# Third exp buffer for the edge ELU pass, and reciprocal counts spread over all six steps of a turn

A Trainium2 kernel in raw Bass, reviewed for correctness before it was run.

## The reference

~~~python
import numpy as np
import jax
import jax.numpy as jnp
def _softmax(x, axis=-1):
    return jax.nn.softmax(x, axis=axis)
def _gelu(x):
    return jax.nn.gelu(x, approximate=True)
def _silu(x):
    return jax.nn.silu(x)
def _sigmoid(x):
    return jax.nn.sigmoid(x)
def _layernorm(x, axis=-1, eps=1e-05):
    m = jnp.mean(x, axis=axis, keepdims=True)
    v = jnp.var(x, axis=axis, keepdims=True)
    return (x - m) / jnp.sqrt(v + eps)
def _scatter_add(tgt, idx, src, axis=0):
    return tgt.at[idx].add(src)
def _segment_sum(src, seg, n):
    return jax.ops.segment_sum(src, seg, n)
kernel_name = 'mk_gnn_preln_d1_gnn_r8_573406'
def setup_inputs(seed: int=0):
    np.random.seed(seed)
    _w = jnp.asarray
    def _rec_inputs():
        import jax
        import jax.numpy as jnp
        _gk = jax.random.key(seed)
        x = -0.000202 + 1 * jax.random.normal(jax.random.fold_in(_gk, 1), (6250, 128), jnp.float32)
        src = jax.random.randint(jax.random.fold_in(_gk, 2), (200000,), 0, 6250, jnp.int32)
        dst = jnp.minimum((6250 * jax.random.uniform(jax.random.fold_in(_gk, 3), (200000,)) ** 2.0).astype(jnp.int32), 49999)
        _o = jnp.argsort(dst, stable=True)
        src = src[_o]
        dst = dst[_o]
        edge_attr_128 = -5.16925e-05 + 1.00005 * jax.random.normal(jax.random.fold_in(_gk, 12), (200000, 128), jnp.float32)
        return (x, src, dst, edge_attr_128)
    x, src, dst, edge_attr_128 = _rec_inputs()
    def _L0_gnn_setup():
        import jax, jax.numpy as jnp
        import numpy as np
        C = 128
        N_NODES = 6250
        N_EDGES = 100000
        BN_EPS = 1e-05
        def batchnorm(h, w, b):
            mu = jnp.mean(h, axis=0)
            var = jnp.mean((h - mu) ** 2, axis=0)
            return (h - mu) * jax.lax.rsqrt(var + BN_EPS) * w + b
        key = jax.random.key(seed)
        ks = jax.random.split(key, 10)
        lim1 = 1.0 / np.sqrt(2 * C)
        lim2 = 1.0 / np.sqrt(2 * C)
        return {'x': jax.random.normal(ks[0], (N_NODES, C), dtype=jnp.float32), 'edge_index': jax.random.randint(ks[1], (2, N_EDGES), 0, N_NODES), 'edge_attr': jax.random.normal(ks[2], (N_EDGES, C), dtype=jnp.float32), 'u': jax.random.normal(ks[3], (256, C), dtype=jnp.float32), 'batch': jax.random.randint(ks[4], (N_NODES,), 0, 256), 'w1': jax.random.uniform(ks[5], (C, 2 * C), jnp.float32, -lim1, lim1), 'b1': jax.random.uniform(ks[6], (C,), jnp.float32, -lim1, lim1), 'bn1_w': jnp.ones((C,), jnp.float32), 'bn1_b': jnp.zeros((C,), jnp.float32), 'w2': jax.random.uniform(ks[7], (C, 2 * C), jnp.float32, -lim2, lim2), 'b2': jax.random.uniform(ks[8], (C,), jnp.float32, -lim2, lim2), 'bn2_w': jnp.ones((C,), jnp.float32), 'bn2_b': jnp.zeros((C,), jnp.float32)}
    _L0_gnn_all = _L0_gnn_setup()
    _L0_gnn_in = {k: v for k, v in _L0_gnn_all.items() if k in ('u', 'w1', 'b1', 'bn1_w', 'bn1_b', 'w2', 'b2', 'bn2_w', 'bn2_b')}
    del _L0_gnn_all
    return {'x': x, 'src': src, 'dst': dst, 'edge_attr_128': edge_attr_128, 'L0_gnn_u': _L0_gnn_in['u'], 'L0_gnn_w1': _L0_gnn_in['w1'], 'L0_gnn_b1': _L0_gnn_in['b1'], 'L0_gnn_bn1_w': _L0_gnn_in['bn1_w'], 'L0_gnn_bn1_b': _L0_gnn_in['bn1_b'], 'L0_gnn_w2': _L0_gnn_in['w2'], 'L0_gnn_b2': _L0_gnn_in['b2'], 'L0_gnn_bn2_w': _L0_gnn_in['bn2_w'], 'L0_gnn_bn2_b': _L0_gnn_in['bn2_b']}
def reference(x, src, dst, edge_attr_128, L0_gnn_u, L0_gnn_w1, L0_gnn_b1, L0_gnn_bn1_w, L0_gnn_bn1_b, L0_gnn_w2, L0_gnn_b2, L0_gnn_bn2_w, L0_gnn_bn2_b):
    import jax
    import jax.numpy as jnp
    def _L0_gnn_ref(x, edge_index, edge_attr, u, batch, w1, b1, bn1_w, bn1_b, w2, b2, bn2_w, bn2_b):
        import jax, jax.numpy as jnp
        import numpy as np
        C = 128
        N_NODES = 6250
        N_EDGES = 100000
        BN_EPS = 1e-05
        def batchnorm(h, w, b):
            mu = jnp.mean(h, axis=0)
            var = jnp.mean((h - mu) ** 2, axis=0)
            return (h - mu) * jax.lax.rsqrt(var + BN_EPS) * w + b
        row, col = (edge_index[0], edge_index[1])
        n = x.shape[0]
        h = jnp.concatenate([x[row], edge_attr], axis=1)
        h = h @ w1.T + b1
        h = jax.nn.elu(batchnorm(h, bn1_w, bn1_b))
        s = jax.ops.segment_sum(h, col, num_segments=n)
        cnt = jax.ops.segment_sum(jnp.ones((h.shape[0],), h.dtype), col, num_segments=n)
        agg = s / jnp.maximum(cnt, 1.0)[:, None]
        out = jnp.concatenate([x, agg], axis=1) @ w2.T + b2
        return jax.nn.elu(batchnorm(out, bn2_w, bn2_b))
    edge_index = jnp.stack([src, dst])
    batch0 = jnp.zeros((6250,), jnp.int32)
    h = jnp.maximum(_layernorm(x, axis=-1), 0.0)
    x = x + _L0_gnn_ref(h, edge_index, edge_attr_128, L0_gnn_u, batch0, L0_gnn_w1, L0_gnn_b1, L0_gnn_bn1_w, L0_gnn_bn1_b, L0_gnn_w2, L0_gnn_b2, L0_gnn_bn2_w, L0_gnn_bn2_b)
    return x
_drawn_inputs = setup_inputs
def setup_inputs(seed=0):
    import zlib
    import numpy as np
    out = dict(_drawn_inputs(seed))
    spreads = {'L0_gnn_bn1_w': (1.0, 0.586),
     'L0_gnn_bn1_b': (0.0, 0.8),
     'L0_gnn_bn2_w': (1.0, 0.2),
     'L0_gnn_bn2_b': (0.0, 0.1)}
    factors = {'L0_gnn_b1': 8.0, 'L0_gnn_b2': 8.0}
    for name, (base, spread) in spreads.items():
        noise = np.random.default_rng([zlib.crc32(name.encode()), seed]).standard_normal(out[name].shape)
        drawn = base * np.exp(spread * noise) if base else spread * noise
        out[name] = jnp.asarray(drawn.astype(out[name].dtype))
    for name, factor in factors.items():
        out[name] = (out[name] * factor).astype(out[name].dtype)
    return out
~~~

## The kernel before

This version passed the check below.

Parts that the change does not touch are left out, as marked.

~~~python
from contextlib import ExitStack
import concourse.bass as bass
from concourse import mybir
F32 = mybir.dt.float32
BF16 = mybir.dt.bfloat16
I32 = mybir.dt.int32
U32 = mybir.dt.uint32
ALU = mybir.AluOpType
ACT = mybir.ActivationFunctionType
AX_X = mybir.AxisListType.X
ds = bass.ds
P = 128
K = 4
GE = P * K
U = 12
H = 3
CU = U // H
EB = 6
NPS = 3
PU = U // 2
WIN = 48
WARM = 96
BANK = 512
LN_EPS = 1e-5
BN_EPS = 1e-5
LT = 7
def wait(eng, sem, value):
    if isinstance(value, int) and value <= 0:
        return
    eng.wait_ge(sem, value)
def norm(it, s, unroll):
    return it + s // unroll, s % unroll
def exists(it):
    return not (isinstance(it, int) and it < 0)
def gnn_kernel(nc, x, src, dst, edge_attr, w1, b1, bn1_w, bn1_b, w2, b2, bn2_w, bn2_b, out):
    N, C = x.shape
    E = edge_attr.shape[0]
    assert C == P
    NT = -(-N // P)
    NP = NT * P
    N_LAST = N - (NT - 1) * P
    LTURNS = NT // LT
    assert LTURNS * LT == NT
    FULL = E // GE
    TURNS = FULL // U
    SHORT = FULL - TURNS * U
    assert TURNS >= 3 and SHORT == EB and FULL % H == 0
    TAIL_ROWS = (E - FULL * GE) // K
    assert 0 < TAIL_ROWS < P and FULL * GE + TAIL_ROWS * K == E
    GROUPS = FULL + 1
    BLK = -(-GROUPS // P)
    B_ROWS = FULL - (BLK - 1) * P
    TAIL_E = TAIL_ROWS * K
    TAIL = (TURNS, SHORT)
    CHUNKS = FULL // H
    SWIN = BANK
    NWIN = -(-N // SWIN)
    TABLE = max(NWIN * SWIN, N + WIN)
    COLS = -(-N // (TURNS - 1))
    assert COLS * (TURNS - 1) <= TABLE and COLS <= GROUPS * K
    CH = BANK
    CHF = N // CH
    U3 = 2
    TURNS3 = CHF // U3
    assert TURNS3 * U3 == CHF and TURNS3 >= 3
    CH_TAIL = N - CHF * CH
    assert CH_TAIL <= P
    p_dram = nc.dram_tensor("p_table", [NP, C], F32, kind="Internal").ap()
    z_dram = nc.dram_tensor("z_edges", [CHUNKS + 1, P, H * GE], F32, kind="Internal").ap()
    base_dram = nc.dram_tensor("base_row_dram", [BLK * P], I32, kind="Internal").ap()
    with ExitStack() as ctx:
        def sb(name, shape, dt=F32):
            return ctx.enter_context(nc.sbuf_tensor(name, shape, dt))
        def sem(name):
            return ctx.enter_context(nc.semaphore(name))
        ps = ctx.enter_context(nc.psum_tensor("ps", [P, 8, BANK], F32))
        ident = sb("ident", [P, P])
        ones_bf = sb("ones_bf", [P, P], BF16)
        minus_half = sb("minus_half", [P, LT])
        minus_one = sb("minus_one", [P, LT])
        ln_eps = sb("ln_eps", [P, LT])
# ... lines 82 to 88 left out
        hT = sb("hT", [P, NP])
        agg = sb("agg", [P, 2, TABLE])
        agg_flat = agg[:, :, :].rearrange("p a n -> p (a n)")
        src_idx = sb("src_idx", [P, GROUPS, K], I32)
        rel_dst = sb("rel_dst", [P, GROUPS, K])
        abs_dst = sb("abs_dst", [P, GROUPS, K])
        base_row = sb("base_row", [1, BLK * P], I32)
        flag = sb("flag", [1, 1], I32)
        IB = BLK * GE
        assert 5 * IB <= 2 * TABLE
        raw = [agg_flat[:, i * IB:(i + 1) * IB] for i in range(5)]
        src_raw = raw[0].bitcast(I32).rearrange("p (j e) -> p j e", j=BLK)
        dst_raw = raw[1].bitcast(I32).rearrange("p (j e) -> p j e", j=BLK)
        src_f, dst_f, rel_f = [r.rearrange("p (j e) -> p j e", j=BLK) for r in raw[2:5]]
        dmin = sb("dmin", [P, BLK])
        dmax = sb("dmax", [P, BLK])
        dspan = sb("dspan", [P, BLK])
        dspan1 = sb("dspan1", [P, 1])
        span_all = sb("span_all", [1, 1])
        base_i = sb("base_i", [P, BLK], I32)
        edge_buf = sb("edge_buf", [P, 2 * EB + U + 4, GE])
        e_buf = edge_buf[:, 0:EB, :]
        z_buf = edge_buf[:, EB:2 * EB, :]
        g_buf = edge_buf[:, 2 * EB:2 * EB + U, :]
        t_buf = edge_buf[:, 2 * EB + U:, :]
        zi_buf = edge_buf[:, 0:U, :]
        f_buf = g_buf[:, 0:6, :]
        m_buf = g_buf[:, 6:12, :]
        x_buf = t_buf
        idx_now = sb("idx_now", [P, U, K], I32)
        hot_bf = sb("hot_bf", [P, NPS, K, WIN], BF16)
        one_hot = sb("one_hot", [P, NPS, 2, K, WARM])
        win_sum = sb("win_sum", [P, 2, 2, WIN])
        stats = sb("stats", [P, GROUPS, 6])
        inverse = src_idx[:, :, :].rearrange("p g k -> p (g k)").bitcast(F32)[:, 0:COLS]
        bn_mv = sb("bn_mv", [P, 2])
        bn_k = sb("bn_k", [P, 5])
        stats2 = sb("stats2", [P, CHF + 1, 6])
        bn2_mv = sb("bn2_mv", [P, 2])
        bn2_k = sb("bn2_k", [P, 5])
        h_st = e_buf[:, 0:2, :].rearrange("p a b -> p (a b)")[:, 0:LT * P]
        hT_st = e_buf[:, 2:4, :].rearrange("p a b -> p (a b)")[:, 0:LT * P]
        p_st = e_buf[:, 4:6, :].rearrange("p a b -> p (a b)")[:, 0:LT * P]
        ln_st = g_buf[:, 0, 0:NT * 6].rearrange("p (t f) -> p t f", f=6)
        ln_mv = g_buf[:, 1, 0:NT * 2].rearrange("p (t f) -> p t f", f=2)
        rstd, ln_bias = [g_buf[:, 2, i * NT:(i + 1) * NT] for i in range(2)]
        x_cleared = sem("x_cleared")
        x_first = sem("x_first")
        x_second = sem("x_second")
        x_in = sem("x_in")
        w_in = sem("w_in")
        vec_in = sem("vec_in")
        idx_cleared = sem("idx_cleared")
        src_in = sem("src_in")
        dst_in = sem("dst_in")
        ident_zero = sem("ident_zero")
# ... lines 145 to 186 left out
        lin_ready = sem("lin_ready")
        elu_ready = sem("elu_ready")
        elu_turned = sem("elu_turned")
        elu_edges = sem("elu_edges")
# ... lines 191 to 204 left out
        slow_added = sem("slow_added")
        cnt_step = sem("cnt_step")
        ratio_ready = sem("ratio_ready")
        mean_ready = sem("mean_ready")
# ... lines 209 to 217 left out
        res_out = [sem(f"res_out{s}") for s in range(U3)]
        e_full = edge_attr[0:FULL * GE, :].rearrange("(g p k) c -> p g (k c)", p=P, k=K)
        e_tail = edge_attr[FULL * GE:E, :].rearrange("(p k) c -> p (k c)", k=K)
        out_full = out[0:CHF * CH, :].rearrange("(n t p) c -> p n t c", p=P, t=CH // P)
# ... lines 222 to 237 left out
        def load_indices(eng, raw_idx, ids, landed):
            b0 = (BLK - 1) * P * GE
            eng.dma_start(raw_idx[:, 0:BLK - 1, :], ids[0:b0].rearrange("(j g e) -> g j e", g=P, e=GE)).then_inc(landed, 16)
            eng.dma_start(raw_idx[0:B_ROWS, BLK - 1, :], ids[b0:FULL * GE].rearrange("(g e) -> g e", e=GE)).then_inc(landed, 16)
            eng.dma_start(raw_idx[B_ROWS:B_ROWS + 1, BLK - 1, 0:TAIL_E],
                          ids[FULL * GE:E].rearrange("(g e) -> g e", g=1)).then_inc(landed, 16)
            eng.dma_start(raw_idx[B_ROWS:B_ROWS + 1, BLK - 1, TAIL_E:GE],
                          ids[FULL * GE:FULL * GE + GE - TAIL_E].rearrange("(g e) -> g e", g=1)).then_inc(landed, 16)
        def node_chunks(eng, step):
            for s in range(U3):
                step(0, s, CH)
# ... lines 249 to 254 left out
        def _(sp):
# ... lines 256 to 277 left out
            def load_edges(it, c):
                n = count(it, c * H)
                half = c % 2
                wait(sp, e_turned, n - EB + H)
                sp.dma_start(e_buf[:, half * H:(half + 1) * H, :], e_full[:, ds(n, H), :]).then_inc(e_in[half], 16)
            def store_z(it, c):
                half = c % 2
                wait(sp, z_saved, count(it, c * H + H))
                sp.dma_start(z_dram[ds(it * CU + c, 1), :, :].rearrange("n p f -> (n p) f"),
                             z_buf[:, half * H:(half + 1) * H, :].rearrange("p a b -> p (a b)")).then_inc(z_out[half], 16)
            def turn_b(it, groups, base_step=False):
                for c in range(groups // H):
# ... lines 290 to 305 left out
            for c in range(n_tail - 2, n_tail):
                store_z(TURNS, c)
            sp.wait_ge(z_saved, GROUPS)
            sp.dma_start(z_dram[CHUNKS, :, 0:TAIL_E], z_buf[:, 0, 0:TAIL_E]).then_inc(z_out[0], 16)
            sp.wait_ge(e_turned, GROUPS)
            sp.wait_ge(z_out[0], 16 * (CHUNKS // 2 + 1))
            sp.wait_ge(z_out[1], 16 * (CHUNKS // 2))
            def load_z(it, c):
                if isinstance(it, int) and it == 0 and c == 2:
                    sp.wait_ge(z_counted, GROUPS)
                wait(sp, elu_ready, (it - 1) * PU + -(-(c * H + H) // 2))
                sp.dma_start(zi_buf[:, c * H:(c + 1) * H, :].rearrange("p a b -> p (a b)"),
                             z_dram[ds(it * CU + c, 1), :, :].rearrange("n p f -> (n p) f")).then_inc(z_in[c], 16)
# ... lines 319 to 323 left out
            with sp.If(wide < WIN):
                edge_turns(sp, turn_c)
                sp.wait_ge(elu_ready, (TURNS - 1) * PU + -(-(SHORT + 1) // 2))
                sp.dma_start(zi_buf[:, SHORT, 0:TAIL_E], z_dram[CHUNKS, :, 0:TAIL_E]).then_inc(z_in[SHORT // H], 16)
            with sp.Else():
                sp.wait_ge(z_counted, GROUPS)
                with sp.Fori(0, CHUNKS) as n:
                    for s in range(H):
                        sp.wait_ge(slow_elu, n * H + s + 1)
                        sp.dma_start(e_buf[:, 0, :], z_dram[ds(n, 1), :, s * GE:(s + 1) * GE].rearrange("n p f -> (n p) f")).then_inc(slow_in, 16)
                sp.wait_ge(slow_elu, FULL + 1)
                sp.dma_start(e_buf[:, 0, 0:TAIL_E], z_dram[CHUNKS, :, 0:TAIL_E]).then_inc(slow_in, 16)
# ... lines 336 to 347 left out
        def _(pool):
# ... lines 349 to 371 left out
            def take_indices(it, c, n):
                for s in range(c * H, c * H + H):
                    wait(pool, g_in[s], 16 * K * it)
                pool.tensor_copy(idx_now[:, c * H:c * H + n, :], src_idx[:, ds(count(it, c * H), n), :]).then_inc(idx_copied, 1)
            def gather(s, rows):
                for k in range(K):
# ... lines 378 to 382 left out
            def turn_b(it, groups):
                for c in range(groups // H):
                    pool.wait_ge(idx_copied, it * CU + c + 1)
                    wait(pool, z_ready, count(it - 1, c * H + H))
                    if isinstance(it, int) and it == TURNS and c == groups // H - 1:
                        take_indices(TURNS, c + 1, 1)
                    else:
                        take_indices(*norm(it, c + 1, CU), H)
                    for s in range(c * H, c * H + H):
# ... lines 392 to 402 left out
            pool.tensor_tensor(bn_k[:, 0:1], bn_k[:, 0:1], minus_half[:, 0:1], ALU.pow).then_inc(bn_root, 1)
            def line(it, q, groups, cols):
                m = it * PU + q
                for c in sorted({2 * q // H, (2 * q + groups - 1) // H}):
                    pool.wait_ge(z_in[c], 16 * (it + 1))
                wait(pool, elu_turned, m - NPS + 1)
            def line_now(it, q, groups, cols):
                f = q % NPS * 2
                pool.tensor_scalar(f_buf[:, f:f + 2, :].rearrange("p a b -> p (a b)")[:, 0:cols],
                                   zi_buf[:, 2 * q:2 * q + 2, :].rearrange("p a b -> p (a b)")[:, 0:cols],
                                   bn_k[:, 1:2], bn_k[:, 4:5], ALU.mult, ALU.add).then_inc(lin_ready, 1)
            def add_window(it, s):
                n = count(it, s)
                base = pool.value_load(base_row[0:1, ds(n, 1)], min_val=0, max_val=N - 1)
                wait(pool, win_copied, it * PU + s // 2 + 1)
                wait(pool, win_added, n)
                table = agg[:, 0, ds(base, WIN)]
                pool.tensor_tensor(table, table, win_sum[:, s // 2 % 2, s % 2, :], ALU.add).then_inc(win_added, 1)
            def turn_c(it, groups):
                for q in range(groups // 2):
                    after, slot = norm(it, q + 2, PU)
                    following = (after, slot, 2, 2 * GE)
                    if isinstance(it, int) and it == TURNS and slot == SHORT // 2:
                        following = (TURNS, slot, 1, TAIL_E)
                    ends = isinstance(it, int) and it == TURNS and slot > SHORT // 2
                    if not ends:
                        line(*following)
                    for s in range(2 * q - 4, 2 * q - 2):
                        before, slot = norm(it, s, U)
                        if exists(before):
                            add_window(before, slot)
                    if not ends:
                        line_now(*following)
            pool.wait_ge(flag_ready, 1)
            pool.wait_ge(base_in, 16)
            pool.wait_ge(bn1_ready, 1)
            wide = pool.value_load(flag[0:1, 0:1], min_val=0, max_val=N)
            with pool.If(wide < WIN):
                pool.wait_ge(z_ready, GROUPS)
                for q in range(2):
                    line(0, q, 2, 2 * GE)
                    line_now(0, q, 2, 2 * GE)
                edge_turns(pool, turn_c)
                for s in range(SHORT - 4, SHORT + 1):
                    add_window(*norm(TURNS, s, U))
                pool.wait_ge(win_added, GROUPS)
            with pool.Else():
                pool.wait_ge(slow_added, GROUPS * NWIN + 1)
            pool.wait_ge(cnt_step, 4 * (TURNS - 1))
            def ratio(it, s, cols):
                n = it * U3 + s
                cs = ds(n * CH, cols)
                wait(pool, mean_ready, n - 1)
                pool.tensor_tensor(z_buf[:, 4 + s, 0:cols], agg[:, 0, cs], agg[:, 1, cs], ALU.mult).then_inc(ratio_ready, 1)
            node_chunks(pool, ratio)
            pool.wait_ge(bn_step, 6)
            pool.tensor_scalar(bn2_k[:, 0:1], bn2_mv[:, 1:2], BN_EPS, None, ALU.add).then_inc(bn_root, 1)
            pool.wait_ge(bn_root, 3)
            pool.tensor_tensor(bn2_k[:, 0:1], bn2_k[:, 0:1], minus_half[:, 0:1], ALU.pow).then_inc(bn_root, 1)
        @block.tensor
        def _(pe):
            pe.wait_ge(consts_ready, 6)
            pe.wait_ge(w_in, 32)
            for i, w in enumerate((w1_sb, w2_sb)):
                for j in range(2):
                    last = pe.transpose(ps[:, 6, (2 * i + j) * C:(2 * i + j + 1) * C], w[:, j * C:(j + 1) * C], ident[:, :])
            last.then_inc(w_turned, 1)
            def turn_indices(what, ready, value, first):
                pe.wait_ge(ready, value)
                for n in range(first, first + BLK):
# ... lines 473 to 476 left out
                    for k in range(K):
                        last = pe.transpose(ps[:, 7 - n % 2, k * P:(k + 1) * P], what[:, n - first, k:GE:K], ident[:, :])
                    last.then_inc(idx_turned, 1)
            turn_indices(src_f, idx_float, 1, 0)
# ... lines 481 to 502 left out
            def turn_edges(it, s, rows):
                n = count(it, s)
                if s % H == 0:
                    pe.wait_ge(e_in[s // H % 2], 16 * (uses(it, s, EB) + 1))
                wait(pe, eT_ready, n - NPS + 1)
                for k in range(K):
                    last = pe.transpose(edge_bank[s % NPS][:, k * rows:(k + 1) * rows],
                                        e_buf[0:rows, s % EB, k * C:(k + 1) * C], ident[0:rows, 0:rows])
                last.then_inc(e_turned, 1)
            def product(it, s, rows):
                n = count(it, s)
                bank = z_bank[s % NPS]
                pe.wait_ge(eT_ready, n + 1)
                wait(pe, z_saved, n - NPS + 1)
                pe.matmul(bank[:, 0:K * rows], wT[:, 1, :], t_buf[:, s % NPS, 0:K * rows], start=True, stop=False)
                pe.wait_ge(g_in[s], 16 * K * (it + 1))
                for k in range(K):
# ... lines 520 to 522 left out
            def window_counts(it, s, rows):
# ... lines 524 to 526 left out
                for k in range(K):
                    last = pe.matmul(win_bank[s % 2][:, 0:WIN], ones_bf[0:rows, :], hot_bf[0:rows, s % NPS, k, :],
                                     start=(k == 0), stop=(k == K - 1))
                last.then_inc(cnt_ready, 1)
            def turn_b(it, groups):
                for s in range(groups):
                    if isinstance(it, int) and it == TURNS and s == groups - 1:
                        turn_edges(*TAIL, TAIL_ROWS)
                    else:
                        turn_edges(*norm(it, s + 1, U), P)
                    window_counts(it, s, P)
# ... lines 538 to 541 left out
            product(*TAIL, TAIL_ROWS)
            pe.wait_ge(z_saved, GROUPS)
            pe.wait_ge(cnt_added, GROUPS + 1)
            pair_bank = [ps[:, 2 * b:2 * b + 2, :] for b in range(2)]
            def turn_elu(it, q, groups, rows):
                m = it * PU + q
                f = q % NPS * 2
                pe.wait_ge(elu_ready, m + 1)
                wait(pe, elu_edges, m - 2 + 1)
                for g in range(groups):
# ... lines 552 to 578 left out
            with pe.Else():
                def slow_group(n, rows):
# ... lines 581 to 585 left out
                    with pe.Fori(0, NWIN) as w:
                        pe.wait_ge(slow_edges, n + 1)
                        step = n * NWIN + w
                        pe.wait_ge(slow_hot, step + 1)
                        pe.wait_ge(slow_added, step + 1)
                        hot = z_buf[0:rows, 2:2 + K, :]
                        for k in range(K):
# ... lines 593 to 601 left out
            def node_product(it, s, cols):
# ... lines 603 to 606 left out
                pe.matmul(edge_bank[s][:, 0:cols], wT[:, 2, :], hT[:, cs], start=True, stop=False)
                pe.matmul(edge_bank[s][:, 0:cols], wT[:, 3, :], t_buf[:, s, 0:cols], start=False, stop=True).then_inc(y_ready, 1)
            def turn_nodes(it, s, cols):
                n = it * U3 + s
                pe.wait_ge(yelu_ready, n + 1)
                wait(pe, res_ready, n - 1)
                for t in range(-(-cols // P)):
                    rows = min(P, cols - t * P)
                    last = pe.transpose(z_bank[s][0:rows, t * C:(t + 1) * C], g_buf[:, 2 + s, t * P:t * P + rows], ident[:, :])
                last.then_inc(yelu_turned, 1)
# ... lines 617 to 619 left out
        def _(act):
# ... lines 621 to 623 left out
            def keep_indices(kept, first):
                for n in range(first, first + BLK):
                    j = n - first
                    act.wait_ge(idx_turned, n + 1)
                    size = min(P, GROUPS - j * P)
                    act.activation(kept[:, j * P:j * P + size, :].rearrange("p g k -> p k g"),
                                   ps[:, 7 - n % 2, :].rearrange("p (k g) -> p k g", k=K)[:, :, 0:size], ACT.Copy).then_inc(idx_kept, 1)
            keep_indices(src_idx, 0)
            tr_bank = ps[:, 0:2, :].rearrange("p a b -> p (a b)")
            def rectify(it):
# ... lines 634 to 649 left out
            def keep_eT(it, s, rows):
                n = count(it, s)
                act.wait_ge(e_turned, n + 1)
                wait(act, z_ready, n - NPS + 1)
                act.activation(t_buf[:, s % NPS, 0:K * rows], edge_bank[s % NPS][:, 0:K * rows], ACT.Copy).then_inc(eT_ready, 1)
            def keep_z(it, s, rows):
                n = count(it, s)
                act.wait_ge(z_ready, n + 1)
                if s % H == 0:
                    wait(act, z_out[s // H % 2], 16 * uses(it, s, EB))
                wait(act, z_counted, n - EB + 1)
                act.activation(z_buf[:, s % EB, 0:K * rows], z_bank[s % NPS][:, 0:K * rows], ACT.Copy).then_inc(z_saved, 1)
            def turn_b(it, groups):
                for s in range(groups):
                    keep_eT(it, s, P)
                    before, slot = norm(it, s - 1, U)
                    if exists(before):
                        keep_z(before, slot, P)
            edge_turns(act, turn_b)
            keep_eT(*TAIL, TAIL_ROWS)
            keep_z(TURNS, SHORT - 1, P)
            keep_z(*TAIL, TAIL_ROWS)
            def exponent(it, q, groups, cols):
                m = it * PU + q
                for c in sorted({2 * q // H, (2 * q + groups - 1) // H}):
                    act.wait_ge(z_in[c], 16 * (it + 1))
                wait(act, elu_ready, m - 2 + 1)
                x = q % 2 * 2
                act.activation(x_buf[:, x:x + 2, :].rearrange("p a b -> p (a b)")[:, 0:cols],
                               zi_buf[:, 2 * q:2 * q + 2, :].rearrange("p a b -> p (a b)")[:, 0:cols], ACT.Exp,
                               bias=bn_k[:, 3:4], scale=bn_k[:, 1:2]).then_inc(exp_ready, 1)
            def keep_elu(it, q, groups, rows):
                m = it * PU + q
                act.wait_ge(elu_turned, m + 1)
                wait(act, win_ready, m - NPS + 1)
                f = q % NPS * 2
                b = q % 2 * 2
                act.activation(m_buf[0:rows, f:f + groups, :], ps[0:rows, b:b + groups, :], ACT.Copy).then_inc(elu_edges, 1)
            def turn_c(it, groups):
                for q in range(groups // 2):
                    if isinstance(it, int) and it == TURNS and q == SHORT // 2 - 1:
                        exponent(TURNS, SHORT // 2, 1, TAIL_E)
                    else:
                        exponent(*norm(it, q + 1, PU), 2, 2 * GE)
                    before, slot = norm(it, q - 1, PU)
                    if exists(before):
                        keep_elu(before, slot, 2, P)
            act.wait_ge(flag_ready, 1)
            wide = act.value_load(flag[0:1, 0:1], min_val=0, max_val=N)
            act.wait_ge(bn1_ready, 1)
            with act.If(wide < WIN):
                act.wait_ge(z_ready, GROUPS)
                exponent(0, 0, 2, 2 * GE)
                edge_turns(act, turn_c)
                keep_elu(TURNS, SHORT // 2 - 1, 2, P)
                keep_elu(TURNS, SHORT // 2, 1, TAIL_ROWS)
            with act.Else():
                def slow_group(n, rows):
                    act.wait_ge(slow_in, 16 * (n + 1))
                    act.activation(t_buf[:, 0, 0:K * rows], e_buf[:, 0, 0:K * rows], ACT.Exp,
                                   bias=bn_k[:, 3:4], scale=bn_k[:, 1:2]).then_inc(slow_exp, 1)
                    act.wait_ge(slow_turned, n + 2)
# ... lines 712 to 720 left out
            def node_exponent(it, s, cols):
                n = it * U3 + s
                wait(act, yelu_turned, n - 1)
                act.activation(t_buf[:, s, 0:cols], hT[:, ds(n * CH, cols)], ACT.Exp,
                               bias=bn2_k[:, 3:4], scale=bn2_k[:, 1:2]).then_inc(yexp_ready, 1)
                act.activation(g_buf[:, 2 + s, 0:cols], hT[:, ds(n * CH, cols)], ACT.Identity,
# ... lines 727 to 731 left out
        def _(dve):
# ... lines 733 to 753 left out
            AHEAD = 3
# ... lines 755 to 766 left out
            dve.wait_ge(idx_float, 2)
            dve.tensor_reduce(dmin[:, :], dst_f, AX_X, ALU.min).then_inc(dminmax, 1)
            dve.tensor_reduce(dmax[:, :], dst_f, AX_X, ALU.max).then_inc(dminmax, 1)
            dve.wait_ge(dminmax, 2)
# ... lines 771 to 795 left out
            def count_hot(it, s, rows):
                n = count(it, s)
                wait(dve, cnt_ready, n - NPS + 1)
                hot(hot_bf[0:rows, s % NPS, :, :], n, 1, rows).then_inc(cnt_hot, 1)
            def add_counts(it, s):
                n = count(it, s)
# ... lines 802 to 815 left out
            add_counts(TURNS, SHORT - 1)
            statistics(TURNS, SHORT - 1, P)
            add_counts(*TAIL)
            statistics(*TAIL, TAIL_ROWS)
            def bn_constants(mv, k, weight, bias, first, root):
                dve.wait_ge(bn_root, root)
                dve.tensor_tensor(k[:, 1:2], k[:, 0:1], weight, ALU.mult).then_inc(bn_step, 1)
                dve.wait_ge(bn_step, first + 1)
                dve.tensor_tensor(k[:, 2:3], mv[:, 0:1], k[:, 1:2], ALU.mult).then_inc(bn_step, 1)
                dve.wait_ge(bn_step, first + 2)
                dve.tensor_tensor(k[:, 3:4], bias, k[:, 2:3], ALU.subtract).then_inc(bn_step, 1)
                dve.wait_ge(bn_step, first + 3)
                dve.tensor_scalar(k[:, 4:5], k[:, 3:4], 1.0, None, ALU.add).then_inc(bn_step, 1)
                dve.wait_ge(bn_step, first + 4)
            dve.wait_ge(z_counted, GROUPS)
            dve.bn_aggr(bn_mv[:, :], stats[:, :, :].rearrange("p n f -> p (n f)")).then_inc(bn_step, 1)
            bn_constants(bn_mv, bn_k, vecs[:, 0:1], vecs[:, 1:2], 1, 2)
            dve.engine_nop().then_inc(bn1_ready, 1)
            def elu(it, q, cols):
                m = it * PU + q
                f = q % NPS * 2
                x = q % 2 * 2
                line = f_buf[:, f:f + 2, :].rearrange("p a b -> p (a b)")[:, 0:cols]
                dve.wait_ge(lin_ready, m + 1)
                dve.wait_ge(exp_ready, m + 1)
                dve.scalar_tensor_tensor(out=line, in0=x_buf[:, x:x + 2, :].rearrange("p a b -> p (a b)")[:, 0:cols],
                                         scalar=1.0, in1=line, op0=ALU.min, op1=ALU.max).then_inc(elu_ready, 1)
            def sum_hot(it, q, groups, rows):
                m = it * PU + q
                wait(dve, win_ready, m - NPS + 1)
                hot(one_hot[0:rows, q % NPS, 0:groups, :, 0:WIN].rearrange("p g k w -> p (g k) w"),
                    count(it, 2 * q), groups, rows).then_inc(hot_ready, 1)
            def copy_windows(it, q, groups):
                m = it * PU + q
                dve.wait_ge(win_ready, m + 1)
                wait(dve, win_added, 2 * (m - 1))
                b = 4 + q % 2 * 2
                dve.tensor_copy(win_sum[:, q % 2, 0:groups, :], ps[:, b:b + groups, 0:WIN]).then_inc(win_copied, 1)
            def invert_counts(n, step):
                now = agg[:, 1, ds(n * COLS, COLS)]
                if step > 0:
                    dve.wait_ge(cnt_step, 4 * n + step)
                if step == 0:
                    dve.tensor_scalar(inverse[:, :], now, 1.0, None, ALU.max).then_inc(cnt_step, 1)
                elif step < 3:
                    half = inverse[:, 0:COLS // 2] if step == 1 else inverse[:, COLS // 2:COLS]
                    dve.reciprocal(half, half).then_inc(cnt_step, 1)
                else:
                    dve.scalar_tensor_tensor(out=now, in0=now, scalar=1.0, in1=inverse[:, :], op0=ALU.min, op1=ALU.mult).then_inc(cnt_step, 1)
            def turn_c(it, groups):
                if not isinstance(it, int):
                    dve.wait_ge(cnt_added, GROUPS + 1)
                for q in range(groups // 2):
                    elu(it, q, 2 * GE)
                    before, slot = norm(it, q - 2, PU)
                    if exists(before):
                        copy_windows(before, slot, 2)
                    sum_hot(it, q, 2, P)
                    if not isinstance(it, int) and q < 4:
                        invert_counts(it - 1, q)
            wide = dve.value_load(flag[0:1, 0:1], min_val=0, max_val=N)
            with dve.If(wide < WIN):
                edge_turns(dve, turn_c)
                elu(TURNS, SHORT // 2, TAIL_E)
                copy_windows(TURNS, SHORT // 2 - 2, 2)
                sum_hot(TURNS, SHORT // 2, 1, TAIL_ROWS)
                copy_windows(TURNS, SHORT // 2 - 1, 2)
                copy_windows(TURNS, SHORT // 2, 1)
            with dve.Else():
                for ahead in (slow_elu, slow_turned, slow_win):
                    dve.engine_nop().then_inc(ahead, 1)
                dve.wait_ge(cnt_added, GROUPS + 1)
                dve.memset(agg[:, 1, :], 0.0).then_inc(slow_added, 1)
                dve.wait_ge(slow_added, 1)
                def slow_group(n, rows):
                    line = z_buf[:, 0, 0:K * rows]
                    now = one_hot[:, 0, 0, 0, 0:K]
                    dve.wait_ge(slow_in, 16 * (n + 1))
                    dve.wait_ge(slow_turned, n + 1)
                    dve.tensor_scalar(line, e_buf[:, 0, 0:K * rows], bn_k[:, 1:2], bn_k[:, 4:5], ALU.mult, ALU.add).then_inc(slow_lin, 1)
                    dve.wait_ge(slow_lin, n + 1)
                    dve.wait_ge(slow_exp, n + 1)
                    dve.scalar_tensor_tensor(out=line, in0=t_buf[:, 0, 0:K * rows], scalar=1.0, in1=line,
                                             op0=ALU.min, op1=ALU.max).then_inc(slow_elu, 1)
                    dve.tensor_copy(now, abs_dst[:, ds(n, 1), :].rearrange("p n k -> p (n k)")).then_inc(slow_dst, 1)
                    with dve.Fori(0, NWIN) as w:
                        step = n * NWIN + w
                        dve.wait_ge(slow_dst, n * (NWIN + 1) + w + 1)
                        dve.wait_ge(slow_win, step + 1)
                        for k in range(K):
                            last = dve.tensor_scalar(z_buf[:, 2 + k, :], iota[:, :], now[:, k:k + 1], None, ALU.is_equal)
                        last.then_inc(slow_hot, 1)
                        dve.wait_ge(slow_hot, step + 1)
                        dve.tensor_scalar(now, now, float(SWIN), None, ALU.subtract).then_inc(slow_dst, 1)
                        dve.wait_ge(slow_win, step + 2)
                        table = agg[:, :, ds(w * SWIN, SWIN)]
                        dve.tensor_tensor(table, table, ps[:, 6:8, :], ALU.add).then_inc(slow_added, 1)
                        dve.wait_ge(slow_added, step + 2)
                with dve.Fori(0, FULL) as n:
                    slow_group(n, P)
                slow_group(FULL, TAIL_ROWS)
                with dve.Fori(0, TURNS - 1) as n:
                    for step in range(4):
                        invert_counts(n, step)
            def mean(it, s, cols):
                n = it * U3 + s
                dve.wait_ge(ratio_ready, n + 1)
                wait(dve, y_ready, n - 1)
                dve.scalar_tensor_tensor(out=t_buf[:, s, 0:cols], in0=agg[:, 1, ds(n * CH, cols)], scalar=0.0,
                                         in1=z_buf[:, 4 + s, 0:cols], op0=ALU.is_gt, op1=ALU.subtract).then_inc(mean_ready, 1)
            def node_statistics(it, s, cols):
                n = it * U3 + s
                dve.wait_ge(y_kept, n + 1)
                dve.bn_stats(stats2[:, ds(n, 1), :].rearrange("p n f -> p (n f)"), hT[:, ds(n * CH, cols)]).then_inc(y_counted, 1)
            def node_elu(it, s, cols):
                n = it * U3 + s
                line = g_buf[:, 2 + s, 0:cols]
                dve.wait_ge(ylin_ready, n + 1)
                dve.wait_ge(yexp_ready, n + 1)
                dve.scalar_tensor_tensor(out=line, in0=t_buf[:, s, 0:cols], scalar=1.0, in1=line,
                                         op0=ALU.min, op1=ALU.max).then_inc(yelu_ready, 1)
            def residual(it, s, cols):
                n = it * U3 + s
                tiles = -(-cols // P)
                rows = min(P, cols)
                dve.wait_ge(yelu_turned, n + 1)
                wait(dve, res_out[s], 16 * it)
# ... lines 943 to 945 left out
            for first, second in ((mean, node_statistics), (node_elu, residual)):
# ... lines 947 to 957 left out
                if first is mean:
                    dve.wait_ge(y_counted, CHF + 1)
                    dve.bn_aggr(bn2_mv[:, :], stats2[:, :, :].rearrange("p n f -> p (n f)")).then_inc(bn_step, 1)
                    bn_constants(bn2_mv, bn2_k, vecs[:, 3:4], vecs[:, 4:5], 6, 4)
                    dve.engine_nop().then_inc(bn2_ready, 1)
_INS = ["x", "src", "dst", "edge_attr_128", "L0_gnn_w1", "L0_gnn_b1", "L0_gnn_bn1_w", "L0_gnn_bn1_b",
        "L0_gnn_w2", "L0_gnn_b2", "L0_gnn_bn2_w", "L0_gnn_bn2_b"]
def kernel(**inputs):
# ... lines 966 to 971 left out
    for name in _INS:
        a = _np.ascontiguousarray(inputs[name])
        arrays[f"in_{name}"] = a
        args.append(nc.dram_tensor(f"in_{name}", a.shape, _mybir.dt.from_np(a.dtype), kind="ExternalInput").ap())
    shape = inputs["x"].shape
    args.append(nc.dram_tensor("out_0", shape, _mybir.dt.float32, kind="ExternalOutput").ap())
# ... lines 978 to 981 left out
~~~

## The change

The edge ELU pass gets three exp buffers instead of two, so ScalarE can run further ahead of VectorE. The third buffer takes the first 1024 columns of the source-index table, which is idle once the gathers are done, and the count-inversion scratch moves behind it. The inversion of the edge counts is cut into six smaller pieces, one per step of a turn, so that no single step on VectorE carries a large reciprocal. `cnt_step` is renumbered with one initial increment, so every piece can wait on the piece before it.

~~~diff
--- before.py
+++ after.py
@@ -56,9 +56,9 @@
     SWIN = BANK
     NWIN = -(-N // SWIN)
     TABLE = max(NWIN * SWIN, N + WIN)
     COLS = -(-N // (TURNS - 1))
-    assert COLS * (TURNS - 1) <= TABLE and COLS <= GROUPS * K
+    assert COLS * (TURNS - 1) <= TABLE and 2 * GE + COLS <= GROUPS * K
     CH = BANK
     CHF = N // CH
     U3 = 2
     TURNS3 = CHF // U3
@@ -113,15 +113,16 @@
         t_buf = edge_buf[:, 2 * EB + U:, :]
         zi_buf = edge_buf[:, 0:U, :]
         f_buf = g_buf[:, 0:6, :]
         m_buf = g_buf[:, 6:12, :]
-        x_buf = t_buf
         idx_now = sb("idx_now", [P, U, K], I32)
         hot_bf = sb("hot_bf", [P, NPS, K, WIN], BF16)
         one_hot = sb("one_hot", [P, NPS, 2, K, WARM])
         win_sum = sb("win_sum", [P, 2, 2, WIN])
         stats = sb("stats", [P, GROUPS, 6])
-        inverse = src_idx[:, :, :].rearrange("p g k -> p (g k)").bitcast(F32)[:, 0:COLS]
+        src_space = src_idx[:, :, :].rearrange("p g k -> p (g k)").bitcast(F32)
+        x_buf = [t_buf[:, b:b + 2, :].rearrange("p a b -> p (a b)") for b in (0, 2)] + [src_space[:, 0:2 * GE]]
+        inverse = src_space[:, 2 * GE:2 * GE + COLS]
         bn_mv = sb("bn_mv", [P, 2])
         bn_k = sb("bn_k", [P, 5])
         stats2 = sb("stats2", [P, CHF + 1, 6])
         bn2_mv = sb("bn2_mv", [P, 2])
@@ -447,9 +448,9 @@
                     add_window(*norm(TURNS, s, U))
                 pool.wait_ge(win_added, GROUPS)
             with pool.Else():
                 pool.wait_ge(slow_added, GROUPS * NWIN + 1)
-            pool.wait_ge(cnt_step, 4 * (TURNS - 1))
+            pool.wait_ge(cnt_step, PU * (TURNS - 1) + 1)
             def ratio(it, s, cols):
                 n = it * U3 + s
                 cs = ds(n * CH, cols)
                 wait(pool, mean_ready, n - 1)
@@ -672,11 +673,10 @@
             def exponent(it, q, groups, cols):
                 m = it * PU + q
                 for c in sorted({2 * q // H, (2 * q + groups - 1) // H}):
                     act.wait_ge(z_in[c], 16 * (it + 1))
-                wait(act, elu_ready, m - 2 + 1)
-                x = q % 2 * 2
-                act.activation(x_buf[:, x:x + 2, :].rearrange("p a b -> p (a b)")[:, 0:cols],
+                wait(act, elu_ready, m - NPS + 1)
+                act.activation(x_buf[q % NPS][:, 0:cols],
                                zi_buf[:, 2 * q:2 * q + 2, :].rearrange("p a b -> p (a b)")[:, 0:cols], ACT.Exp,
                                bias=bn_k[:, 3:4], scale=bn_k[:, 1:2]).then_inc(exp_ready, 1)
             def keep_elu(it, q, groups, rows):
                 m = it * PU + q
@@ -833,13 +833,12 @@
             dve.engine_nop().then_inc(bn1_ready, 1)
             def elu(it, q, cols):
                 m = it * PU + q
                 f = q % NPS * 2
-                x = q % 2 * 2
                 line = f_buf[:, f:f + 2, :].rearrange("p a b -> p (a b)")[:, 0:cols]
                 dve.wait_ge(lin_ready, m + 1)
                 dve.wait_ge(exp_ready, m + 1)
-                dve.scalar_tensor_tensor(out=line, in0=x_buf[:, x:x + 2, :].rearrange("p a b -> p (a b)")[:, 0:cols],
+                dve.scalar_tensor_tensor(out=line, in0=x_buf[q % NPS][:, 0:cols],
                                          scalar=1.0, in1=line, op0=ALU.min, op1=ALU.max).then_inc(elu_ready, 1)
             def sum_hot(it, q, groups, rows):
                 m = it * PU + q
                 wait(dve, win_ready, m - NPS + 1)
@@ -852,15 +851,15 @@
                 b = 4 + q % 2 * 2
                 dve.tensor_copy(win_sum[:, q % 2, 0:groups, :], ps[:, b:b + groups, 0:WIN]).then_inc(win_copied, 1)
             def invert_counts(n, step):
                 now = agg[:, 1, ds(n * COLS, COLS)]
-                if step > 0:
-                    dve.wait_ge(cnt_step, 4 * n + step)
+                dve.wait_ge(cnt_step, PU * n + step + 1)
                 if step == 0:
                     dve.tensor_scalar(inverse[:, :], now, 1.0, None, ALU.max).then_inc(cnt_step, 1)
-                elif step < 3:
-                    half = inverse[:, 0:COLS // 2] if step == 1 else inverse[:, COLS // 2:COLS]
-                    dve.reciprocal(half, half).then_inc(cnt_step, 1)
+                elif step < PU - 1:
+                    part = -(-COLS // (PU - 2))
+                    part = inverse[:, (step - 1) * part:min(step * part, COLS)]
+                    dve.reciprocal(part, part).then_inc(cnt_step, 1)
                 else:
                     dve.scalar_tensor_tensor(out=now, in0=now, scalar=1.0, in1=inverse[:, :], op0=ALU.min, op1=ALU.mult).then_inc(cnt_step, 1)
             def turn_c(it, groups):
                 if not isinstance(it, int):
@@ -870,10 +869,11 @@
                     before, slot = norm(it, q - 2, PU)
                     if exists(before):
                         copy_windows(before, slot, 2)
                     sum_hot(it, q, 2, P)
-                    if not isinstance(it, int) and q < 4:
+                    if not isinstance(it, int):
                         invert_counts(it - 1, q)
+            dve.engine_nop().then_inc(cnt_step, 1)
             wide = dve.value_load(flag[0:1, 0:1], min_val=0, max_val=N)
             with dve.If(wide < WIN):
                 edge_turns(dve, turn_c)
                 elu(TURNS, SHORT // 2, TAIL_E)
@@ -914,9 +914,9 @@
                 with dve.Fori(0, FULL) as n:
                     slow_group(n, P)
                 slow_group(FULL, TAIL_ROWS)
                 with dve.Fori(0, TURNS - 1) as n:
-                    for step in range(4):
+                    for step in range(PU):
                         invert_counts(n, step)
             def mean(it, s, cols):
                 n = it * U3 + s
                 dve.wait_ge(ratio_ready, n + 1)
~~~

## The check

The check is the build for the chip, then a run in the instruction-level simulator with its race detector on. The run must end, and the outputs must be finite and agree with the reference within bounds. The ways it can end:

A. it passes
B. a data race: two accesses to the same memory (SBUF, PSUM or DRAM) that nothing orders, a PSUM bank conflict among them
C. a semaphore race: a wait that different increments can meet, or an increment or clear that is not ordered with a wait and can change what the wait sees
D. deadlock or hang: instructions wait on each other for ever, whether the build finds the cycle, the simulator stops, or the run times out
E. NaN or inf turns up in an output or on the way
F. wrong values: finite, but they differ from the reference by more than the check allows
G. a read of memory that was never written or still holds another tile's data, or an access out of bounds
H. the build refuses the kernel: no space, an operand or instruction that the hardware rules do not allow, or a check of the builder such as low-precision accumulation
I. the chip stops the program with an error

## The review, before the run

Sizes: N=6250 and E=200000 give FULL=390, GROUPS=391, TURNS=32, SHORT=6, PU=6, NPS=3 and COLS=ceil(6250/31)=202.

**Reuse of `src_idx` (least trusted place).** ScalarE now writes `src_space[:, 0:1024]` in `exponent` when `q % NPS == 2`, as early as turn 0. The only visible reader of `src_idx` is GpSimd's `take_indices`.
- Its last call is `take_indices(TURNS, c + 1, 1)`, for group 390.
- Each copy increments `idx_copied`. `turn_b` waits on that before it gathers. The tail gather's own wait is in omitted lines, and `idx_now` already needed it.
- The gather raises `g_in`, and `product` waits `g_in[s]` before its `z_ready` increment.
- ScalarE waits `act.wait_ge(z_ready, GROUPS)` before the first `exponent`, and `bn1_ready` before that.

So every index read is ordered before the first exp write. The gathers take their offsets from `idx_now`, not from `src_idx`. ScalarE's own earlier writes in `keep_indices` precede the same chain.

**Overlap inside `src_idx`.** The exp buffer takes columns 0–1023 and `inverse` takes 1024–1225 of 1564. They are disjoint, and `2 * GE + COLS <= GROUPS * K` holds (1226 ≤ 1564).

**Exp buffer rotation.** Buffers 0 and 1 are `t_buf` slots 0–1 and 2–3, and buffer 2 is separate.
- Since PU=6 is a multiple of 3, `q % NPS` equals `m % 3` across turns. Slot (it+1, 0) after q=5 falls on buffer 0 as it should.
- `wait(act, elu_ready, m - NPS + 1)` means elu m-3 has finished, and that is the previous reader of this buffer.
- `elu` still waits `exp_ready, m + 1` before it reads.
- The tail runs as q=3 on buffer 0 with 320 columns in both writer and reader.
- The first writes to `t_buf` follow all PE products, through the same `z_ready` wait.

**Side effects of the weaker ScalarE wait.** `load_z` refills `zi_buf` on `elu_ready`, which already implies the matching exp and line reads. `keep_elu` has its own waits on `elu_turned` and `win_ready`. `line` protects `f_buf` through `elu_turned`. None of these used the removed slack. A weaker wait adds no cycle.

**`cnt_step` counts.**
- The nop before the `If` gives 1 on both paths. Piece (n, step) waits `PU * n + step + 1`, which is exactly 1 plus the earlier pieces.
- The 31 dynamic turns have six values of q each, so the total is 1+186=187. GpSimd waits `PU * (TURNS - 1) + 1` = 187.
- The slow path has `Fori(0, TURNS - 1)` with `range(PU)` and gives the same total.
- All increments come from VectorE and each waits for the one before, so no wait can be met by the wrong increment.

**Inversion pieces.** Step 0 fills all 202 columns. Steps 1–4 take [0:51], [51:102], [102:153] and [153:202], covering each column once. Step 5 multiplies into `agg[:, 1]`. The step-0 wait also orders the next turn's overwrite after the last read of `inverse`. The table range is 31·202=6262, inside 6656. `cnt_added` is awaited before the first piece on both paths.

**Third pass.** GpSimd's `ratio` starts after `win_added` reaches GROUPS (on the fast branch) and `cnt_step` reaches 187. It reads finished counts, and the edge pass has finished with `zi_buf` and `t_buf`.

**Legality and numerics.** All operands start at partition 0 as fp32 with 4-byte alignment. The bitcast view was already in use for `inverse`. There is no new SBUF allocation. PSUM addresses and their semaphores are unchanged. The arithmetic on each element is the same, and every element read has been written first.

What remains is an unseen use of `x_buf` or `src_idx` in omitted lines. The slow and node passes name `t_buf` directly where they are visible.

Chances: A 92, B 3, C 1, D 1, E 0.5, F 1, G 0.5, H 1, I 0.

Forecast: A.

## The result

The version passed the check.

## An earlier try

An earlier version of this change failed with a data race:

~~~text
RaceCondition: Single-core race (core 0)
WRITE(src_idx) without proper synchronization with prior op READ(src_idx) which is DVE instruction #1348, but this WRITE is only synchronized with DVE instructions through #1345.
Prior Instruction I-4958 : DVE TensorScalarPtr wait:S[cnt_step]>=R[DVE_tmp_4809] out=[dt.float32@agg_set:R[DVE_tmp_4837][[13312, 128], [1, 202]]] in=[dt.float32@agg_set:R[DVE_tmp_4837][[13312, 128], [1, 202]], 1, dt.float32@src_idx_set+1024:[[1564, 128], [1, 202]]] op0=AluOpType.min reverse0=False op1=AluOpType.mult reverse1=False apply_transpose=False is_tensor_scalar_addr=False is_scalar_tensor_tensor=True is_tensor_tensor_scan=False negate_second_output=False  update:S[cnt_step]++1
Current Instruction I-4830 : DVE TensorScalarPtr out=[dt.float32@src_idx_set+1024:[[1564, 128], [1, 202]]] in=[dt.float32@agg_set:R[DVE_tmp_4837][[13312, 128], [1, 202]], 1] op0=AluOpType.max reverse0=False op1=AluOpType.bypass reverse1=False apply_transpose=False is_tensor_scalar_addr=False is_scalar_tensor_tensor=False is_tensor_tensor_scan=False negate_second_output=False  update:S[cnt_step]++1
~~~

From that version to this one:

~~~diff
--- before.py
+++ after.py
@@ -443,19 +443,19 @@
                 for q in range(2):
                     line(0, q, 2, 2 * GE)
                     line_now(0, q, 2, 2 * GE)
                 edge_turns(pool, turn_c)
                 for s in range(SHORT - 4, SHORT + 1):
                     add_window(*norm(TURNS, s, U))
                 pool.wait_ge(win_added, GROUPS)
             with pool.Else():
                 pool.wait_ge(slow_added, GROUPS * NWIN + 1)
-            pool.wait_ge(cnt_step, PU * (TURNS - 1))
+            pool.wait_ge(cnt_step, PU * (TURNS - 1) + 1)
             def ratio(it, s, cols):
                 n = it * U3 + s
                 cs = ds(n * CH, cols)
                 wait(pool, mean_ready, n - 1)
                 pool.tensor_tensor(z_buf[:, 4 + s, 0:cols], agg[:, 0, cs], agg[:, 1, cs], ALU.mult).then_inc(ratio_ready, 1)
             node_chunks(pool, ratio)
             pool.wait_ge(bn_step, 6)
             pool.tensor_scalar(bn2_k[:, 0:1], bn2_mv[:, 1:2], BN_EPS, None, ALU.add).then_inc(bn_root, 1)
             pool.wait_ge(bn_root, 3)
@@ -846,20 +846,19 @@
                     count(it, 2 * q), groups, rows).then_inc(hot_ready, 1)
             def copy_windows(it, q, groups):
                 m = it * PU + q
                 dve.wait_ge(win_ready, m + 1)
                 wait(dve, win_added, 2 * (m - 1))
                 b = 4 + q % 2 * 2
                 dve.tensor_copy(win_sum[:, q % 2, 0:groups, :], ps[:, b:b + groups, 0:WIN]).then_inc(win_copied, 1)
             def invert_counts(n, step):
                 now = agg[:, 1, ds(n * COLS, COLS)]
-                if step > 0:
-                    dve.wait_ge(cnt_step, PU * n + step)
+                dve.wait_ge(cnt_step, PU * n + step + 1)
                 if step == 0:
                     dve.tensor_scalar(inverse[:, :], now, 1.0, None, ALU.max).then_inc(cnt_step, 1)
                 elif step < PU - 1:
                     part = -(-COLS // (PU - 2))
                     part = inverse[:, (step - 1) * part:min(step * part, COLS)]
                     dve.reciprocal(part, part).then_inc(cnt_step, 1)
                 else:
                     dve.scalar_tensor_tensor(out=now, in0=now, scalar=1.0, in1=inverse[:, :], op0=ALU.min, op1=ALU.mult).then_inc(cnt_step, 1)
             def turn_c(it, groups):
@@ -867,18 +866,19 @@
                     dve.wait_ge(cnt_added, GROUPS + 1)
                 for q in range(groups // 2):
                     elu(it, q, 2 * GE)
                     before, slot = norm(it, q - 2, PU)
                     if exists(before):
                         copy_windows(before, slot, 2)
                     sum_hot(it, q, 2, P)
                     if not isinstance(it, int):
                         invert_counts(it - 1, q)
+            dve.engine_nop().then_inc(cnt_step, 1)
             wide = dve.value_load(flag[0:1, 0:1], min_val=0, max_val=N)
             with dve.If(wide < WIN):
                 edge_turns(dve, turn_c)
                 elu(TURNS, SHORT // 2, TAIL_E)
                 copy_windows(TURNS, SHORT // 2 - 2, 2)
                 sum_hot(TURNS, SHORT // 2, 1, TAIL_ROWS)
                 copy_windows(TURNS, SHORT // 2 - 1, 2)
                 copy_windows(TURNS, SHORT // 2, 1)
             with dve.Else():
~~~

## Which parts matter

Each of these was run through the same check:

- the change without its part at lines 874 to 918 (from `if not isinstance(it, int) and q < 4:`) of the kernel before: deadlocked ("DeadlockException: Deadlock detected! / simulate(): machine quiescent with 5 timeline(s) still parked — deadlock: /   core 0 I-1171: parked on SemWait { wait: SyncWait { sync_type: semaphore, id: 175, ant_name: Some("win_copied"), wait_mode: sem_ge_reg, wait_value: None, wait_reg: Some("Pool_tmp_1168") }, receive_overhead_ns: 8 }")

## Why

**Reuse of `inverse`.** `invert_counts` fills the scratch at step 0, and step 5 reads all of it into `agg`. The next turn's step 0 overwrites it.
- In the earlier try, step 0 had no wait. The race report pairs a write of `src_idx_set+1024` with `op0=AluOpType.max`, which is step 0, with a prior read with `min` and `mult`, which is the last step. The write was ordered only "through #1345", and the read is #1348. Issue order on one engine did not count as synchronization.
- The current line is `dve.wait_ge(cnt_step, PU * n + step + 1)`. For step 0 of round n it asks for 6n+1: the initial increment plus all six from every earlier round. The last read of `inverse` must therefore be complete. The earlier try and this version differ only in this wait, the initial increment and GpSimd's threshold, so the wait is the repair.

**Why the kernel before passed without that wait.** By the code, its last step sat at q=3. Step 0 of the next turn follows `elu` at m, which waits for an exponent that had waited `elu_ready, m - 2 + 1`. That reaches `elu` at q=4 of the previous turn, issued after the last step. The change moves the last step to q=5, which is beyond this path even with the old exponent wait; the new `m - NPS + 1` reaches back to `elu` at q=3. The report's "through #1345" lies three DVE instructions before the read, while by the code `elu` at q=3 or at q=4 is further back than that. So some other path, not wholly in the printed lines, reached further and still stopped short. None of this was run on its own.

**The initial increment.** Step 0 of round 0 waits for 1, and only `invert_counts` and the new `dve.engine_nop().then_inc(cnt_step, 1)` raise `cnt_step`.
- The run without lines 874 to 918 had no nop, kept `q < 4` and `range(4)`, and still had the new waits. It deadlocked.
- In code order, VectorE in the first turn with a register-held `it` passes `elu`, `copy_windows` and `sum_hot` for q=0, then reaches step 0. It waits for an increment that no earlier instruction makes.
- GpSimd's `add_window` waits on `win_copied`, raised by a `copy_windows` that VectorE issues only after that point. So GpSimd waits for VectorE, and VectorE for a missing increment. The message names only GpSimd's wait; VectorE's place is read from the code.
- That run restored several things at once. With the nop but still `q < 4`, round 1 would wait for 7 with only 5 made, so the run does not separate the two causes.

**The threshold on GpSimd.** Thirty-one rounds of six plus one give 187, which is `PU * (TURNS - 1) + 1`. With the initial increment, the earlier try's 186 would be met before the last multiply into `agg[:, 1]` had finished, so this wait alone would no longer cover that multiply (not run). On the fast branch GpSimd has by then also waited for `win_added`, behind a `copy_windows` that VectorE issues after that multiply.

**The third exp buffer.** Columns 0 to 1023 hold exponents and 1024 to 1225 hold `inverse`. Leaving `inverse` at column 0 would have made the two overlap (not run). ScalarE first waits `z_ready, GROUPS`. Behind that stand the products, the gathers they wait for in `g_in`, and the index copies, so the index table is no longer read.

**Rotation.** `exponent` and `elu` both use `q % NPS`, and `m - NPS + 1` means the `elu` three steps back has finished. This fits only because PU=6 is a multiple of 3. The same wait with two buffers would let a buffer be overwritten before it is read (not run).

**Not settled.** The deadlocked run was parked on `win_copied`, which only the fast branch waits for. If the passing run used the same inputs, the slow branch's `range(PU)` was not exercised. No run shows a gain in time.

## On a chip

The simulator reported a write after a read on one engine; the Trainium skill's page "VectorE: DVE Perf Modes" measures only the read-after-write case as unsafe without a semaphore, so whether the earlier try would go wrong on a chip is open. Nothing shown tells whether the third buffer saves time there, and the slow branch depends on inputs that may not have been tried.

## The review in hindsight

The forecast was right. The deciding step is "The step-0 wait also orders the next turn's overwrite after the last read of `inverse`", together with the count "exactly 1 plus the earlier pieces". The earlier try confirms the first, and the run with a part left out is consistent with the second.

The ranking was somewhat off. "Least trusted" went to the index reads of `src_idx`, while the order that had really failed was the reuse of `inverse` from one turn to the next, which got one sentence.

"None of these used the removed slack" lists `zi_buf`, `keep_elu` and `f_buf` only. For those it holds. The old two-buffer wait had also given one order of step 0 after the last step of the turn before, but by the code it would not reach a last step at q=5 either (not run). The explicit wait gives that order here.

## What to carry to other kernels

When work on a scratch buffer is spread over more of a loop turn, check the write that starts the next turn against the last read of this one: an order that came indirectly from other waits can stop short, and issue order on the same engine did not satisfy the race detector. If the first piece is given a wait, count the initial increment, every per-turn increment and every consumer's threshold together. Leaving the initial increment and the new step counts out while keeping the new waits deadlocked here.
